# A change to a kernel

A Trainium2 kernel in raw Bass. Each change is traced through the code before it is run; then its result is given, and at the end why.

## The inputs

The reference program's inputs, by name, type and shape:

~~~text
x: float32 [3125, 256]
src: int32 [50000]
dst: int32 [50000]
edge_attr_64: float32 [50000, 64]
L0_gnn_W1: float32 [256, 256]
L0_gnn_b1: float32 [256]
L0_gnn_W2: float32 [256, 256]
L0_gnn_b2: float32 [256]
L0_gnn_W3: float32 [256, 256]
L0_gnn_b3: float32 [256]
L1_gnn_Wv: float32 [256, 256]
L1_gnn_bv: float32 [256]
L1_gnn_wq: float32 [256]
L1_gnn_bq: float32 []
L1_gnn_wk: float32 [256]
L1_gnn_bk: float32 []
L2_gnn_eps: float32 []
L2_gnn_ee_w1: float32 [64, 256]
L2_gnn_ee_b1: float32 [256]
L2_gnn_ee_w2: float32 [256, 256]
L2_gnn_ee_b2: float32 [256]
L2_gnn_w1: float32 [256, 1024]
L2_gnn_b1: float32 [1024]
L2_gnn_g1: float32 [1024]
L2_gnn_be1: float32 [1024]
L2_gnn_w2: float32 [1024, 1024]
L2_gnn_b2: float32 [1024]
L2_gnn_g2: float32 [1024]
L2_gnn_be2: float32 [1024]
L2_gnn_w3: float32 [1024, 256]
L2_gnn_b3: float32 [256]
L2_gnn_bn_g: float32 [256]
L2_gnn_bn_b: float32 [256]
L3_gnn_W1: float32 [256, 256]
L3_gnn_a1_src: float32 [256]
L3_gnn_a1_dst: float32 [256]
L3_gnn_b1: float32 [256]
L3_gnn_W2: float32 [256, 256]
L3_gnn_a2_src: float32 [256]
L3_gnn_a2_dst: float32 [256]
L3_gnn_b2: float32 [256]
~~~

## The kernel

This version passes the check below. Parts that the changes do not touch are left out, as marked.

~~~python
import numpy as np
from contextlib import ExitStack
import concourse.bass as bass
from concourse import mybir
F32 = mybir.dt.float32
F16 = mybir.dt.float16
BF16 = mybir.dt.bfloat16
I32 = mybir.dt.int32
U16 = mybir.dt.uint16
ALU = mybir.AluOpType
ACT = mybir.ActivationFunctionType
AX = mybir.AxisListType
N, D, E, EDIM, HID = 3125, 256, 50000, 64, 1024
P = 125
NB = N // P
NPAIR = E // (2 * P)
PAD = 128
LO = 2048.0
BIG = 1e30
LN_EPS = 1e-5
SLOPE = 0.2
GB = 5
NG = NB // GB
W, SUBS = 42, 3
NS = SUBS * NB
# ... lines 26 to 30 left out
def sb_of(nc, ctx):
    return lambda name, shape, dt: ctx.enter_context(nc.sbuf_tensor(name, shape, dt))
def sem_of(nc, ctx):
    def sem(name):
        TAKEN.append(nc.alloc_semaphore(name))
        return TAKEN[-1]
    return sem
# ... lines 38 to 43 left out
def stage_windows(nc, k, dst, srcT, dstT):
    with ExitStack() as ctx:
        sb, sem = sb_of(nc, ctx), sem_of(nc, ctx)
        H, T = NPAIR // 2, 4
# ... lines 48 to 64 left out
        s_in, s_tab, s_diag, s_row, s_win, s_out, s_ids = (sem(x) for x in (
            "w_in", "w_tables", "w_diag", "w_rows", "w_windows", "w_out", "w_ids"))
        rows = k.ps[0:NS, 0:2, 0:T * H].rearrange("p m (s h) -> p m s h", s=T)
        with nc.Block() as block:
# ... lines 69 to 161 left out
            def _(pe):
                pe.wait_ge(s_diag, 1)
                for m in range(2):
                    for s in range(T):
                        mm = pe.matmul(rows[:, m, s, :], ones[:, :], diag[:, m, s, :], start=(s == 0), stop=True,
                                       skip_group_check=True)
                mm.then_inc(s_row, 1)
def stage_edges(nc, k, eaT, ee_w1, ee_b1, x):
    SCALE = 16.0
    B_HI, B_LO = EDIM, 96
    FROM, MANY = range(2)
    HALF = 12
    with ExitStack() as ctx:
        sb, sem = sb_of(nc, ctx), sem_of(nc, ctx)
# ... lines 176 to 182 left out
        w_hi = sb("w_hi_e", [128, D], F16)
# ... lines 184 to 188 left out
        e_out = sb("e_out", [W, 2, SUBS, D + 1], F32)
        s_w, s_set, s_store, s_mstore, s_deg = (sem(x) for x in ("e_w", "e_set", "e_store", "e_mstore", "e_deg"))
        s_ea, s_fhi, s_fcopy, s_flo, s_mlp, s_r, s_hot, s_marks, s_acc, s_out_a, s_out_v, s_free, s_masks, s_mfree = (
# ... lines 192 to 198 stand in the diff
            return k.ps[0:W, 3 * h + 2, 64:64 + D + 1]
        def next_window(eng, regs, s):
            for n, reg in regs.items():
                eng.reg_load(reg, k.windows[0:1, 2 * s + n:2 * s + n + 1] if isinstance(s, int)
# ... lines 203 to 230 left out
        with nc.Block() as block:
            @block.sync
            def _(sp):
# ... lines 234 to 241 left out
                with sp.Fori(0, NS) as s:
# ... lines 243 to 245 left out
                    with sp.Fori(0, many) as _:
# ... lines 247 to 251 left out
                        sp.dma_start(ea[:, bass.ds(t % 2, 1)].rearrange("p a e -> p (a e)"),
                                     eaT[:, bass.ds(at_tile * P, 2 * P)]).then_inc(s_ea, 16)
                        sp.reg_add(done, done, 1)
                        sp.reg_add(tile, tile, 2)
                t = sp.snap(done)
                sp.wait_ge(s_flo, t + 1)
# ... lines 258 to 267 stand in the diff
                def body(b, side):
                    pool.wait_ge(s_out_a, b * SUBS + (SUBS + 2))
                    pool.wait_ge(s_out_v, b * SUBS + (SUBS + 2))
                    pool.sem_inc(s_seen, 1)
                    pool.dma_start(dram(k.a_dram, b), a_out[:, side].rearrange("p c n -> p (c n)")).then_inc(s_store, 16)
                    rows = dram(k.e_dram, b)
                    pool.dma_start(rows[0:2 * W].rearrange("(s p) d -> p s d", s=2), e_out[:, side, 0:2]).then_inc(s_store, 16)
# ... lines 275 to 280 stand in the diff
                    pool.wait_ge(s_mstore, b * 16 + 16)
                    pool.sem_inc(s_mfree, 1)
                body(0, 0)
# ... lines 284 to 290 stand in the diff
                dve.memset(w_in[EDIM:128, 1, :], 0.0)
                dve.drain().then_inc(s_set, 1)
                dve.memset(zero[:], 0.0)
                dve.memset(r[:, :, D:D + 1], SCALE)
# ... lines 295 to 317 left out
                def low_features():
                    t = dve.snap(done)
                    dve.wait_ge(s_fhi, t + 1)
                    dve.scalar_tensor_tensor(f_hilo[EDIM:128], slot_of(ea[EDIM:128], t), SCALE, f_hilo[EDIM:128], ALU.mult,
                                             ALU.subtract).then_inc(s_flo, 1)
# ... lines 323 to 402 left out
            def _(pe):
# ... lines 404 to 419 left out
                def body(s, h, part, b, side, half):
                    def visit(first):
# ... lines 422 to 434 left out
                        for i in range(2):
# ... lines 436 to 439 left out
                            mm.then_inc(s_used[i], 1)
                        pe.wait_ge(s_hot, t + 1)
                        pe.wait_ge(s_r, t + 1)
                        for i in range(2):
                            mm = pe.matmul(esum(h), dst_hot[:, i, :], r[:, i, :], start=False, stop=False,
                                           skip_group_check=True)
                        mm.then_inc(s_acc, 1)
# ... lines 447 to 457 left out
def at(s, lag, first=0):
    return not isinstance(s, int) or first <= s - lag < NB
def slot(s, lag, i):
    return (i - lag) % GB
BANK3 = (0, 1, 0, 1, 2)
def split(dve, hi, lo, x2048):
    dve.tensor_scalar(hi, x2048, 1.0 / LO, None, ALU.mult)
    dve.drain()
# ... lines 466 to 507 stand in the diff
    return t[:, bass.ds(b, 1), :].rearrange("p a n -> p (a n)")
def col(t, b):
    return t[:, b:b + 1] if isinstance(b, int) else t[:, bass.ds(b, 1)]
class Ring:
    def __init__(self, nc, ctx, name):
        self.tile = sb_of(nc, ctx)(name, [128, GB, N], F16)
        self.loaded = [sem_of(nc, ctx)(f"{name}{i}") for i in range(GB)]
        self.passes = 0
    def load(self, sp, k, i, b):
        src = k.a_dram[b] if isinstance(b, int) else k.a_dram[bass.ds(b, 1)].rearrange("a p n -> (a p) n")
        sp.dma_start(self.tile[:, i, :], src).then_inc(self.loaded[i], 16)
class Own:
    SCALE, TOP = 64.0, 256.0
    def __init__(self, nc, ctx, name, w, bias, rb1=None, eps=None):
        sb, sem = sb_of(nc, ctx), sem_of(nc, ctx)
        self.wt = sb(f"{name}_w", [128, 2, D], F32)
        self.brow = sb(f"{name}_bias", [P, D], F32)
        self.src = [w.rearrange("(h p) n -> p h n", h=2), row_bcast(bias, P, D)]
# ... lines 526 to 533 left out
        self.w_hi = sb(f"{name}_w_hi", [128, 2, D], F16)
        self.w_lo = sb(f"{name}_w_lo", [128, 2, D], F16)
        self.s_split = sem(f"{name}_split")
    def load(self, sp):
        for tile, src in zip(self.into, self.src):
            sp.dma_start(tile[:], src).then_inc(self.s_w, 16)
    def split(self, dve):
        dve.wait_ge(self.s_w, 16 * self.many)
        dve.tensor_scalar(self.w_hi[:], self.wt[:], self.SCALE, None, ALU.mult)
        dve.drain()
        dve.scalar_tensor_tensor(self.w_lo[:], self.wt[:], self.SCALE, self.w_hi[:], ALU.mult, ALU.subtract)
        dve.drain().then_inc(self.s_split, 1)
class Projection:
    def __init__(self, nc, ctx, name, w, bias, wq, wk, bq=None, bk=None):
        self.name, self.w, self.bias, self.wq, self.wk, self.bq, self.bk = name, w, bias, wq, wk, bq, bk
        sb = sb_of(nc, ctx)
# ... lines 550 to 556 left out
        sb = sb_of(nc, ctx)
# ... lines 558 to 560 left out
    def load(self, sp):
        sp.dma_start(self.wt[:, :, 0:D], self.w.rearrange("(h p) n -> p h n", h=2)).then_inc(self.s_w, 16)
        sp.dma_start(self.wqk[:, 0, :], row_bcast(self.wq, 128, D)).then_inc(self.s_w, 16)
        sp.dma_start(self.wqk[:, 1, :], row_bcast(self.wk, 128, D)).then_inc(self.s_w, 16)
        if self.bias is not None:
            sp.dma_start(self.brow[:], row_bcast(self.bias, P, D)).then_inc(self.s_w, 16)
            sp.dma_start(self.bqk[:, 0:1], row_bcast(self.bq, P, 1)).then_inc(self.s_w, 16)
            sp.dma_start(self.bqk[:, 1:2], row_bcast(self.bk, P, 1)).then_inc(self.s_w, 16)
# ... lines 569 to 588 left out
class MlpWeights:
    SCALE = 64.0
    MANY = 2 + HID // 128
    def __init__(self, nc, ctx, w):
        sb, sem = sb_of(nc, ctx), sem_of(nc, ctx)
        self.w1 = w["w1"].rearrange("(c p) n -> p c n", p=128)
        self.w2 = w["w2"].rearrange("(c p) n -> p c n", p=128)
        self.vectors = [w[v].rearrange("(c p) -> p c", p=128) for v in ("g1", "be1", "g2", "be2")]
        self.hi = sb("mw_hi", [128, self.MANY, HID], F16)
        self.lo = sb("mw_lo", [128, self.MANY, HID], F16)
        self.cols = sb("mw_cols", [128, 4, HID // 128], F32)
# ... lines 600 to 615 stand in the diff
        z = sb("z", [P, GB, D], F32)
        zmax = sb("zmax", [P, GB], F32)
        down = sb("down", [P, GB], F32)
        up = sb("up", [P, GB], F32)
        zt_hi = sb("zt_hi", [128, GB, 2, P], F16)
# ... lines 621 to 642 stand in the diff
                    for q in range(2):
                        sp.dma_start(staged[:, q], mw.w1[:, q]).then_inc(mw.s_in[q], 16)
# ... lines 645 to 746 stand in the diff
                    dve.tensor_scalar(zmax[:, i:i + 1], zmax[:, i:i + 1], 1e-30, None, ALU.max)
# ... lines 748 to 831 stand in the diff
        self.qmax = sb_of(nc, ctx)(f"{name}_qmax", [P, GB, P], F32)
        self.s_mask = [sem_of(nc, ctx)(f"{name}_mask{n}") for n in range(NG)]
        self.s_max = sem_of(nc, ctx)(f"{name}_max")
        self.counts = sb_of(nc, ctx)(f"{name}_counts", [128, NG, GB, GB * P], F16)
        self.s_cnt = [sem_of(nc, ctx)(f"{name}_cnt{n}") for n in range(NG)]
def piece(dram, g, n):
    src = dram[g * GB:(g + 1) * GB] if isinstance(g, int) else dram[bass.ds(g * GB, GB)]
    return src.rearrange("b p n -> p b n")[:, :, n * GB * P:(n + 1) * GB * P]
def stage_project(nc, k, name, mx, source, norm, pw):
    with ExitStack() as ctx:
        sb0, sem0 = sb_of(nc, ctx), sem_of(nc, ctx)
        sb = lambda n, s, d: sb0(f"{name}_{n}", s, d)
        sem = lambda n: sem0(f"{name}_{n}")
        wt, base, bias = pw.wt, pw.base, pw.bias
        if bias is not None:
            brow = pw.brow
# ... lines 848 to 851 left out
        s_x, s_tr, s_xt, s_y, s_h, s_var, s_root, s_shift, s_q, s_seen = (sem(x) for x in (
            "x", "tr", "xt", "y", "h", "var", "root", "shift", "q", "seen"))
        ps_t = [k.ps[:, m, 0:2 * P].rearrange("p (h n) -> p h n", h=2) for m in range(3)]
        ps_y = [k.ps[0:P, 3 + m, 0:D + 2] for m in range(3)]
        with nc.Block() as block:
            @block.sync
            def _(sp):
                for n in range(NG):
                    sp.dma_start(mx.masks[:, n], piece(k.m_dram, 0, n)).then_inc(mx.s_mask[n], 16)
                for n in range(NG):
                    sp.dma_start(mx.counts[:, n], piece(k.a_dram, 0, n)).then_inc(mx.s_cnt[n], 16)
                for n in range(NG):
                    sp.wait_ge(mx.s_max, GB * (n + 1) + 1)
                    sp.dma_start(mx.masks[:, n], piece(k.m_dram, 1, n)).then_inc(mx.s_mask[n], 16)
# ... lines 866 to 905 left out
            def _(dve):
# ... lines 907 to 912 left out
                def step(s, i, it=None):
# ... lines 914 to 920 left out
                    if at(s, 2):
                        b = s - 2
                        y = ps_y[BANK3[slot(s, 2, i)]]
                        dve.wait_ge(s_y, s - 1)
                        dve.scalar_tensor_tensor(blk(qk, b), y[:, D:D + 2], 1.0, base[:], ALU.mult,
                                                 ALU.add).then_inc(s_q, 1)
                        if bias is not None:
                            dve.tensor_tensor(blk(k.h, b)[:, 0:D], y[:, 0:D], brow[:], ALU.add).then_inc(s_h, 1)
# ... lines 929 to 950 left out
                for i in range(GB):
                    step(NB + i, i)
                dve.drain()
                for v, out in enumerate((k.q, k.kk)):
# ... lines 955 to 996 stand in the diff
    UNITS = (NB + 1) // 2
    with ExitStack() as ctx:
        sb0, sem0 = sb_of(nc, ctx), sem_of(nc, ctx)
        sb = lambda n, s, d: sb0(f"{name}_{n}", s, d)
        sem = lambda n: sem0(f"{name}_{n}")
        masks, qmax, s_mask, s_max = mx.masks, mx.qmax, mx.s_mask, mx.s_max
        counts, s_cnt = mx.counts, mx.s_cnt
        brow = sb("bias", [P, D], F32)
        top = sb("top", [P, GB], F32)
# ... lines 1006 to 1013 left out
        s_w, s_qmax, s_tr, s_rcol, s_bc, s_r, s_e, s_x, s_p, s_pv, s_out, s_set = (sem(v) for v in (
            "w", "qmax", "tr", "rcol", "bc", "r", "e", "x", "p", "pv", "out", "set"))
        s_relu = sem("relu")
        s_seen = sem("seen")
# ... lines 1018 to 1174 left out
                def turn(g):
                    pe.wait_ge(s_qmax, g + 1)
                    if not isinstance(g, int) or g >= 1:
                        pe.wait_ge(s_r, g)
                    many, one = spread(0)
                    for j in range(GB):
                        tr = pe.transpose(many[:, j, :] if j < 4 else one, qmax[:, j, :], k.ident[0:P, 0:P])
                    tr.then_inc(s_tr, 1)
# ... lines 1183 to 1206 left out
def stage_mlp(nc, k, w, mw):
    KH = HID // 128
    US, WS = 16.0, 64.0
    TOP = 256.0
    with ExitStack() as ctx:
        sb, sem = sb_of(nc, ctx), sem_of(nc, ctx)
# ... lines 1213 to 1218 left out
        rows = sb("m_rows", [P, 2, HID], F32)
# ... lines 1220 to 1230 left out
        mv = sb("m_mv", [P, 3, 2], F32)
# ... lines 1232 to 1234 left out
        s_w, s_in, s_tr0, s_ht = sem("m_w"), sem("m_in"), sem("m_tr0"), sem("m_ht")
        s_mm = [sem("m_mm1"), sem("m_mm2"), sem("m_mm3")]
        s_var = [sem("m_var1"), sem("m_var2"), sem("m_var3")]
        s_root = [sem("m_root1"), sem("m_root2"), sem("m_root3")]
        s_scale = [sem("m_scale1"), sem("m_scale2")]
        s_un = [sem("m_un1"), sem("m_un2")]
        s_tr = [sem("m_tr1"), sem("m_tr2")]
# ... lines 1242 to 1250 left out
        loops = sb("loops", [P, NB, P], F16)
# ... lines 1252 to 1313 left out
                def turn(l, b):
                    pe.wait_ge(s_un[l], b + 1)
                    for c in range(KH):
                        tr = pe.transpose(ps_u[:, c // 4, c % 4, :], un[:, l, c * 128:(c + 1) * 128], k.ident[0:P, 0:P])
                        if c % 4 == 3:
                            tr.then_inc(s_tr[l], 1)
# ... lines 1320 to 1548 left out
        sem = sem_of(nc, ctx)
        s_var, s_root, s_norm, s_store = sem("o_var"), sem("o_root"), sem("o_norm"), sem("o_store")
        rows = out.rearrange("(b p) d -> p b d", p=P)
        with nc.Block() as block:
            @block.scalar
            def _(act):
                act.wait_ge(s_var, 1)
                act.activation(k.rstd[:], k.rstd[:], ACT.Sqrt).then_inc(s_root, 1)
            @block.vector
            def _(dve):
                norm_factors(dve, k, s_var, s_root)
                for n in range(NG):
                    for b in range(n * GB, (n + 1) * GB):
                        norm_block(dve, k, blk(k.xs, b), b)
                    dve.drain().then_inc(s_norm, 1)
            @block.sync
            def _(sp):
                for n in range(NG):
                    sp.wait_ge(s_norm, n + 1)
                    sp.dma_start(rows[:, n * GB:(n + 1) * GB], groups_of(k.xs)[n]).then_inc(s_store, 16)
                sp.wait_ge(s_store, 16 * NG)
def program(nc, ins, outs):
    TAKEN.clear()
    with ExitStack() as ctx:
        sb = sb_of(nc, ctx)
        k = Core()
        k.ps = ctx.enter_context(nc.psum_tensor("ps", [128, 8, 512], F32))
        k.ident = sb("ident", [128, 128], F32)
        k.ident16 = sb("ident16", [P, P], F16)
        k.deg, k.deg1, k.dinv, k.dinv_lo, k.rstd, k.mean, k.q, k.kk, k.q_slope = (sb(v, [P, NB], F32) for v in (
            "deg", "deg1", "dinv", "dinv_lo", "rstd", "mean", "q", "kk", "q_slope"))
        k.xs = sb("xs", [P, NB, D], F32)
        k.stats = sb("stats", [P, NB, 6], F32)
        k.mv = sb("mv", [P, NB, 2], F32)
        k.windows_dram = nc.dram_tensor("windows_dram", (NS, 2), I32).ap()
        k.a_dram = nc.dram_tensor("a_dram", (NB, 128, N), F16).ap()
        k.m_dram = nc.dram_tensor("m_dram", (NB, 128, N), BF16).ap()
        k.e_dram = nc.dram_tensor("e_dram", (NB, P, D + 1), F32).ap()
# ... lines 1587 to 1598 left out
        p3 = Projection(nc, ctx, "p3", ins["L3_gnn_W1"], None, ins["L3_gnn_a1_src"], ins["L3_gnn_a1_dst"])
        p4 = Projection(nc, ctx, "p4", ins["L3_gnn_W2"], None, ins["L3_gnn_a2_src"], ins["L3_gnn_a2_dst"])
        first = ExitStack()
        p1 = Projection(nc, first, "p1", ins["L1_gnn_Wv"], ins["L1_gnn_bv"], ins["L1_gnn_wq"], ins["L1_gnn_wk"],
                        ins["L1_gnn_bq"], ins["L1_gnn_bk"])
        with ExitStack() as gcn:
            sbg = sb_of(nc, gcn)
# ... lines 1606 to 1615 stand in the diff
            mx = Maxima(nc, att, "m1")
            stage_project(nc, k, "p1", mx, k.xs, True, p1)
# ... lines 1618 to 1621 left out
        w = {v: ins["L2_gnn_" + v] for v in (
            "w1", "w2", "w3", "b1", "b2", "b3", "g1", "be1", "g2", "be2", "bn_g", "bn_b")}
        mw = MlpWeights(nc, mid, w)
        with ExitStack() as gin:
# ... lines 1626 to 1633 stand in the diff
        k.h = sb("h_att2", [P, NB, D + 1], F32)
        with ExitStack() as att:
# ... lines 1636 to 1648 left out
def kernel(**inputs):
# ... lines 1650 to 1658 left out
    ins = {n: nc.dram_tensor("in_" + n, v.shape, mybir.dt.from_np(v.dtype), kind="ExternalInput").ap()
# ... lines 1660 to 1664 left out
~~~

## The check

Each version is built for the chip and then run in the instruction-level simulator with its race detector on. The run must end, and the outputs must be finite and agree with the reference within bounds. A version can fail by a data race, a semaphore race, a deadlock, NaN or inf, wrong values, a read of memory that it has not written, or a refusal by the build. The simulator fills memory that was never written with NaN and refuses most reads of bytes that still belong to an earlier tile.

## Change 1, to the kernel above

~~~diff
--- before.py
+++ after.py
@@ -192,7 +192,7 @@
             sem(x) for x in ("e_ea", "e_fhi", "e_fcopy", "e_flo", "e_mlp", "e_r", "e_hot", "e_marks", "e_acc", "e_out_a",
                              "e_out_v", "e_free", "e_masks", "e_mfree"))
         s_used = [sem("e_used0"), sem("e_used1")]
-        s_seen, s_stored = sem("e_seen"), sem("e_stored")
+        s_seen = sem("e_seen")
         s_x = sem("e_x")
         mlp = k.ps[0:P, 6, :].rearrange("p (i f) -> p i f", i=2)
         def esum(h):
@@ -258,10 +258,6 @@
                 sp.wait_ge(s_fcopy, t + 1)
                 sp.wait_ge(s_ea, t * 16 + 16)
                 sp.dma_start(ea[:, bass.ds(t % 2, 1)].rearrange("p a e -> p (a e)"), eaT[:, 0:2 * P]).then_inc(s_ea, 16)
-                sp.wait_ge(s_stored, 1)
-                with nc.allow_non_contiguous_dma(reason="one column"):
-                    sp.dma_start(k.deg[:], k.e_dram[:, :, D].rearrange("b p -> p b")).then_inc(s_deg, 16)
-                sp.wait_ge(s_deg, 16)
             @block.gpsimd
             def _(pool):
                 pool.dma_start(k.xs[:], x.rearrange("(b p) d -> p b d", p=P)).then_inc(s_x, 16)
@@ -275,6 +271,8 @@
                     pool.dma_start(rows[2 * W:P], e_out[0:P - 2 * W, side, 2]).then_inc(s_store, 16)
                     pool.wait_ge(s_store, b * 48 + 48)
                     pool.sem_inc(s_free, 1)
+                    with nc.allow_non_contiguous_dma(reason="one column"):
+                        pool.dma_start(col(k.deg, b), rows[:, D:D + 1]).then_inc(s_deg, 16)
                     pool.wait_ge(s_masks, b + 2)
                     pool.sem_inc(s_seen, 1)
                     pool.dma_start(dram(k.m_dram, b), m_out[:]).then_inc(s_mstore, 16)
@@ -284,7 +282,7 @@
                 with pool.Fori(0, NB // 2) as it:
                     body(it * 2 + 1, 1)
                     body(it * 2 + 2, 0)
-                pool.sem_inc(s_stored, 1)
+                pool.wait_ge(s_deg, 16 * NB)
                 pool.wait_ge(s_x, 16)
             @block.vector
             def _(dve):
@@ -466,42 +464,6 @@
     return dve.scalar_tensor_tensor(lo, hi, -LO, x2048, ALU.mult, ALU.add)
 def groups_of(tile):
     return [tile[:, g * GB:(g + 1) * GB] for g in range(NG)]
-def stage_first_split(nc, k, ring, parts, owns):
-    with ExitStack() as ctx:
-        sb, sem = sb_of(nc, ctx), sem_of(nc, ctx)
-        g = sb("first_g", [P, NB, D], F32)
-        s_deg, s_root, s_g, s_hi = sem("f_deg"), sem("f_root"), sem("f_g"), sem("f_hi")
-        with nc.Block() as block:
-            @block.sync
-            def _(sp):
-                for i in range(GB):
-                    ring.load(sp, k, i, i)
-                for own in owns:
-                    own.load(sp)
-            @block.scalar
-            def _(act):
-                act.wait_ge(s_deg, 1)
-                act.activation(k.dinv[:], k.deg1[:], ACT.Sqrt).then_inc(s_root, 1)
-                for n, (src, out) in enumerate(zip(groups_of(g), groups_of(parts))):
-                    act.wait_ge(s_g, n + 1)
-                    act.mul(out[:, :, 0:D], src, 1.0 / LO).then_inc(s_hi, 1)
-            @block.vector
-            def _(dve):
-                dve.tensor_scalar(k.deg1[:], k.deg[:], 1.0, None, ALU.add).then_inc(s_deg, 1)
-                dve.wait_ge(s_root, 1)
-                dve.reciprocal(k.dinv[:], k.dinv[:])
-                dve.drain()
-                dve.tensor_scalar(k.dinv_lo[:], k.dinv[:], LO, None, ALU.mult)
-                dve.drain()
-                for n in range(NG + 1):
-                    if n < NG:
-                        scale = k.dinv_lo[:, n * GB:(n + 1) * GB].unsqueeze(2).to_broadcast([P, GB, D])
-                        dve.tensor_tensor(groups_of(g)[n], groups_of(k.xs)[n], scale, ALU.mult).then_inc(s_g, 1)
-                    if n >= 1:
-                        dve.wait_ge(s_hi, n)
-                        out = groups_of(parts)[n - 1]
-                        dve.scalar_tensor_tensor(out[:, :, D:2 * D], out[:, :, 0:D], -LO, groups_of(g)[n - 1],
-                                                 ALU.mult, ALU.add)
 def blk(t, b):
     if isinstance(b, int):
         return t[:, b, :]
@@ -600,16 +562,79 @@
         self.ymax = sb("mw_ymax", [P, NB], F32)
         self.s_in = [sem("mw_in0"), sem("mw_in1")]
         self.s_hi, self.s_lo, self.s_cols = sem("mw_hi"), sem("mw_lo"), sem("mw_cols")
-def stage_aggregate(nc, k, name, ring, last_pass, parts, finish, own, out_parts=None, mw=None, then=()):
-    gin = finish == "gin"
+def norm_factors(dve, k, s_var, s_root):
+    for b in range(NB):
+        dve.bn_aggr(k.mv[:, b, :], k.stats[:, b, :])
+    dve.drain()
+    dve.tensor_scalar(k.rstd[:], k.mv[:, :, 1], LN_EPS, None, ALU.add).then_inc(s_var, 1)
+    dve.tensor_copy(k.mean[:], k.mv[:, :, 0])
+    dve.wait_ge(s_root, 1)
+    dve.reciprocal(k.rstd[:], k.rstd[:])
+    dve.drain()
+def norm_block(dve, k, out, b):
+    return dve.tensor_scalar(out, blk(k.xs, b), col(k.mean, b), col(k.rstd, b), ALU.subtract, ALU.mult)
+def bank_of(i):
+    return i
+class Split:
+    def __init__(self, nc, ctx, name, normalise, scratch):
+        sem = sem_of(nc, ctx)
+        self.normalise, self.scratch = normalise, scratch
+        self.s_root, self.s_given, self.s_hi, self.s_g, self.s_lo, self.s_ready = (
+            sem(f"{name}_{v}") for v in ("root", "given", "hi", "g", "lo", "ready"))
+    def act(self, act, k, parts):
+        act.wait_ge(self.s_ready, 1)
+        root = k.rstd if self.normalise else k.dinv
+        act.activation(root[:], root[:] if self.normalise else k.deg1[:], ACT.Sqrt).then_inc(self.s_root, 1)
+        for n, out in enumerate(groups_of(parts)):
+            act.wait_ge(self.s_given, n + 1)
+            if not self.normalise:
+                act.mul(out[:, :, 0:D], self.scratch[n % 2], 1.0 / LO).then_inc(self.s_hi, 1)
+                continue
+            x = groups_of(k.xs)[n]
+            act.copy(out[:, :, 0:D], x).then_inc(self.s_hi, 1)
+            if n >= 2:
+                act.wait_ge(self.s_lo, (n - 1) * GB)
+            act.mul(self.scratch[n % 2], x, LO).then_inc(self.s_g, 1)
+    def dve_first(self, dve, k):
+        if self.normalise:
+            for b in range(NB):
+                dve.bn_aggr(k.mv[:, b, :], k.stats[:, b, :])
+            dve.drain()
+            dve.tensor_scalar(k.rstd[:], k.mv[:, :, 1], LN_EPS, None, ALU.add).then_inc(self.s_ready, 1)
+            dve.tensor_copy(k.mean[:], k.mv[:, :, 0])
+            dve.wait_ge(self.s_root, 1)
+            dve.reciprocal(k.rstd[:], k.rstd[:])
+        else:
+            dve.tensor_scalar(k.deg1[:], k.deg[:], 1.0, None, ALU.add).then_inc(self.s_ready, 1)
+            dve.wait_ge(self.s_root, 1)
+            dve.reciprocal(k.dinv[:], k.dinv[:])
+            dve.drain()
+            dve.tensor_scalar(k.dinv_lo[:], k.dinv[:], LO, None, ALU.mult)
+        dve.drain()
+    def dve_group(self, dve, k, parts, n):
+        if n < NG:
+            if self.normalise:
+                for b in range(n * GB, (n + 1) * GB):
+                    norm_block(dve, k, blk(k.xs, b), b)
+                dve.drain().then_inc(self.s_given, 1)
+            else:
+                scale = k.dinv_lo[:, n * GB:(n + 1) * GB].unsqueeze(2).to_broadcast([P, GB, D])
+                dve.tensor_tensor(self.scratch[n % 2], groups_of(k.xs)[n], scale, ALU.mult).then_inc(self.s_given, 1)
+        if n >= 1:
+            out = groups_of(parts)[n - 1]
+            dve.wait_ge(self.s_hi, n)
+            if self.normalise:
+                dve.wait_ge(self.s_g, n)
+            dve.scalar_tensor_tensor(out[:, :, D:2 * D], out[:, :, 0:D], -LO, self.scratch[(n - 1) % 2],
+                                     ALU.mult, ALU.add).then_inc(self.s_lo, GB)
+def stage_aggregate(nc, k, name, ring, passes, at_once, ahead, owns, mw=None, then=()):
+    gin = mw is not None
+    TAIL_A, TAIL_B, TAIL_C = 18, 21, 24
     with ExitStack() as ctx:
         sb0, sem0 = sb_of(nc, ctx), sem_of(nc, ctx)
         sb = lambda n, s, d: sb0(f"{name}_{n}", s, d)
         sem = lambda n: sem0(f"{name}_{n}")
         a_ring = ring.tile
-        before = ring.passes * NG * 16
-        ring.passes += 1
-        brow = own.brow
         for projection in then:
             projection.scratch(nc, ctx)
         z_lo = sb("z_lo", [P, 3, D], F32)
@@ -621,22 +646,30 @@
         zt_lo = sb("zt_lo", [128, GB, 2, P], F16)
         t = sb("t", [P, D], F32)
         g = sb("g", [P, D], F32)
-        s_agg, s_loop, s_zlo, s_top, s_zs, s_tr, s_zhi, s_ztlo, s_y, s_post = (sem(x) for x in (
-            "agg", "loop", "zlo", "top", "zs", "tr", "zhi", "ztlo", "y", "post"))
+        (s_agg, s_loop, s_zlo, s_top, s_zs, s_tr, s_zhi, s_ztlo, s_y, s_post, s_parts) = (
+            [sem(f"{x}{n}") for n in range(len(passes))]
+            for x in ("agg", "loop", "zlo", "top", "zs", "tr", "zhi", "ztlo", "y", "post", "parts"))
         ps_t = k.ps[:, 6, 0:2 * P].rearrange("p (h n) -> p h n", h=2)
         ps_y = k.ps[0:P, 7, 0:D]
         if gin:
             e_in = sb("e_in", [P, GB, D], F32)
             er = sb("er", [P, GB, D], F32)
-            rb1row, eps1 = own.rb1row, own.eps1
             s_e = [sem(f"e{i}") for i in range(GB)]
             s_er = sem("er")
             staged = sb("staged", [128, 2, HID], F32)
+            first_scratch = [z[:], er[:]]
+        else:
+            g_in = sb("g_in", [P, 2, GB, D], F32)
+            first_scratch = [g_in[:, 0], g_in[:, 1]]
+        prelude = Split(nc, ctx, f"{name}_split", gin, first_scratch)
+        rows_of = er if gin else z
         with nc.Block() as block:
             @block.sync
             def _(sp):
-                for projection in then:
-                    projection.load(sp)
+                for i in range(GB):
+                    ring.load(sp, k, i, i)
+                for own in owns:
+                    own.load(sp)
                 if gin:
                     for i in range(GB):
                         sp.dma_start(e_in[:, i, :], k.e_dram[i][:, 0:D]).then_inc(s_e[i], 16)
@@ -645,102 +678,137 @@
                     for n, v in enumerate(mw.vectors):
                         with nc.allow_non_contiguous_dma(reason="4 vectors of 1024"):
                             sp.dma_start(mw.cols[:, n, :], v).then_inc(mw.s_cols, 16)
-                with sp.Fori(1, NG) as it:
-                    for i in range(GB):
-                        b = it * GB + i
-                        sp.wait_ge(s_agg, it * GB + (i - GB + 1))
-                        ring.load(sp, k, i, b)
-                        if gin:
-                            sp.wait_ge(s_er, it * GB + (i - GB + 1))
-                            sp.dma_start(e_in[:, i, :], k.e_dram[bass.ds(b, 1), :, 0:D].rearrange("a p n -> (a p) n")).then_inc(s_e[i], 16)
-                        if gin and i >= 3:
-                            q = i - 3
-                            sp.wait_ge(mw.s_lo, it * 2 + (q - 1))
-                            sp.dma_start(staged[:, q], mw.w2[:, bass.ds(it * 2 + (q - 2), 1)].rearrange("p a n -> p (a n)")
-                                         ).then_inc(mw.s_in[q], 16)
+                for n in range(len(passes)):
+                    with sp.Fori(1, NG) as it:
+                        for i in range(GB):
+                            b = it * GB + i
+                            sp.wait_ge(s_agg[n], it * GB + (i - GB + 1))
+                            ring.load(sp, k, i, b)
+                            if gin:
+                                sp.wait_ge(s_er, it * GB + (i - GB + 1))
+                                sp.dma_start(e_in[:, i, :], k.e_dram[bass.ds(b, 1), :, 0:D].rearrange("a p n -> (a p) n")).then_inc(s_e[i], 16)
+                            if gin and i >= 3:
+                                q = i - 3
+                                sp.wait_ge(mw.s_lo, it * 2 + (q - 1))
+                                sp.dma_start(staged[:, q], mw.w2[:, bass.ds(it * 2 + (q - 2), 1)].rearrange("p a n -> p (a n)")
+                                             ).then_inc(mw.s_in[q], 16)
+                    if n < len(passes) - 1:
+                        for i in range(GB):
+                            sp.wait_ge(s_agg[n], NB - GB + i + 1)
+                            ring.load(sp, k, i, i)
                 if gin:
                     sp.wait_ge(mw.s_cols, 64)
-                if not last_pass:
-                    for i in range(GB):
-                        sp.wait_ge(s_agg, NB - GB + i + 1)
-                        ring.load(sp, k, i, i)
+            if then:
+                @block.gpsimd
+                def _(pool):
+                    for projection in then:
+                        projection.load(pool)
             @block.tensor
             def _(pe):
-                pe.wait_ge(own.s_split, 1)
-                def step(s, i, it=None):
-                    if at(s, 0):
-                        pe.wait_ge(s_loop, s + 1)
-                        bank = BANK3[i]
-                        for c in range(NB):
-                            mm = pe.matmul(k.ps[0:P, bank, :], a_ring[0:P, i, c * P:(c + 1) * P], parts[:, c, :],
-                                           start=(c == 0), stop=(c == NB - 1))
-                        mm.then_inc(s_agg, 1)
-                    if at(s, 1):
-                        j = slot(s, 1, i)
-                        src = er if gin else z
-                        pe.wait_ge(s_zs, s)
-                        if not isinstance(s, int) or s >= 2:
-                            pe.wait_ge(s_zhi, s - 1)
-                            pe.wait_ge(s_ztlo, s - 1)
-                        for h in range(2):
-                            tr = pe.transpose(ps_t[:, h, :], src[:, j, h * 128:(h + 1) * 128], k.ident[0:P, 0:P])
-                        tr.then_inc(s_tr, 1)
-                    if at(s, 2):
-                        j = slot(s, 2, i)
-                        pe.wait_ge(s_zhi, s - 1)
-                        pe.wait_ge(s_ztlo, s - 1)
-                        if not isinstance(s, int) or s >= 3:
-                            pe.wait_ge(s_post, s - 2)
-                        for h in range(2):
-                            for part_z, part_w in ((zt_hi, own.w_hi), (zt_hi, own.w_lo), (zt_lo, own.w_hi)):
-                                mm = pe.matmul(ps_y, part_z[:, j, h, :], part_w[:, h, :],
-                                               start=(h == 0 and part_z is zt_hi and part_w is own.w_hi),
-                                               stop=(h == 1 and part_z is zt_lo))
-                        mm.then_inc(s_y, 1)
-                for i in range(GB):
-                    step(i, i)
-                with pe.Fori(1, NG) as it:
-                    for i in range(GB):
-                        step(it * GB + i, i, it)
-                for i in range(2):
-                    step(NB + i, i)
+                def sums(n, s, i, first, end):
+                    parts = passes[n][0]
+                    if first == 0:
+                        pe.wait_ge(s_loop[n], s + 1)
+                    for c in range(first, end):
+                        mm = pe.matmul(k.ps[0:P, bank_of(i), :], a_ring[0:P, i, c * P:(c + 1) * P], parts[:, c, :],
+                                       start=(c == 0), stop=(c == NB - 1), skip_group_check=True)
+                    if end == NB:
+                        mm.then_inc(s_agg[n], 1)
+                def turn(n, s, i):
+                    pe.wait_ge(s_zs[n], s + 1)
+                    if not isinstance(s, int) or s >= 1:
+                        pe.wait_ge(s_zhi[n], s)
+                        pe.wait_ge(s_ztlo[n], s)
+                    for h in range(2):
+                        tr = pe.transpose(ps_t[:, h, :], rows_of[:, i, h * 128:(h + 1) * 128], k.ident[0:P, 0:P])
+                    tr.then_inc(s_tr[n], 1)
+                def weigh(n, s, i):
+                    own = owns[n]
+                    pe.wait_ge(s_zhi[n], s + 1)
+                    pe.wait_ge(s_ztlo[n], s + 1)
+                    if not isinstance(s, int) or s >= 1:
+                        pe.wait_ge(s_post[n], s)
+                    elif n >= 1:
+                        pe.wait_ge(s_post[n - 1], NB)
+                    for h in range(2):
+                        for part_z, part_w in ((zt_hi, own.w_hi), (zt_hi, own.w_lo), (zt_lo, own.w_hi)):
+                            mm = pe.matmul(ps_y, part_z[:, i, h, :], part_w[:, h, :],
+                                           start=(h == 0 and part_z is zt_hi and part_w is own.w_hi),
+                                           stop=(h == 1 and part_z is zt_lo))
+                    mm.then_inc(s_y[n], 1)
+                def opening(n, together):
+                    given = prelude.s_lo if n == 0 else s_parts[n - 1]
+                    def piece_of(first, end):
+                        pe.wait_ge(given, end)
+                        for s in range(together):
+                            sums(n, s, s, first, end)
+                    if n == 0:
+                        for m in range(NG):
+                            piece_of(m * GB, (m + 1) * GB)
+                    else:
+                        piece_of(0, TAIL_A)
+                        turn(n - 1, NB - 1, GB - 1)
+                        weigh(n - 1, NB - 2, GB - 2)
+                        piece_of(TAIL_A, TAIL_B)
+                        weigh(n - 1, NB - 1, GB - 1)
+                        piece_of(TAIL_B, TAIL_C)
+                        piece_of(TAIL_C, NB)
+                for n in range(len(passes)):
+                    together = at_once if n == 0 else ahead
+                    opening(n, together)
+                    pe.wait_ge(owns[n].s_split, 1)
+                    for s in range(together, GB):
+                        sums(n, s, s, 0, NB)
+                        for u in range(1 if s == together else s, s + 1):
+                            turn(n, u - 1, u - 1)
+                            if u >= 2:
+                                weigh(n, u - 2, u - 2)
+                    with pe.Fori(1, NG) as it:
+                        for i in range(GB):
+                            sums(n, it * GB + i, i, 0, NB)
+                            turn(n, it * GB + (i - 1), (i - 1) % GB)
+                            weigh(n, it * GB + (i - 2), (i - 2) % GB)
+                last = len(passes) - 1
+                turn(last, NB - 1, GB - 1)
+                weigh(last, NB - 2, GB - 2)
+                weigh(last, NB - 1, GB - 1)
             @block.scalar
             def _(act):
-                def step(s, i, it=0):
-                    if at(s, 0):
-                        act.wait_ge(s_agg, s + 1)
-                        act.mul(z_lo[:, BANK3[i], :], k.ps[0:P, BANK3[i], D:2 * D], 1.0 / LO).then_inc(s_zlo, 1)
-                    if at(s, 0):
-                        act.wait_ge(s_top, s + 1)
-                        rows = er if gin else z
-                        act.activation(rows[:, i, :], rows[:, i, :], ACT.Copy, scale=up[:, i:i + 1]).then_inc(s_zs, 1)
-                    if at(s, 1):
-                        act.wait_ge(s_tr, s)
-                        if not isinstance(s, int) or s >= GB + 1:
-                            act.wait_ge(s_y, s - GB)
-                        act.copy(zt_hi[:, slot(s, 1, i)], ps_t).then_inc(s_zhi, 1)
-                    if gin and it is not None and i in (1, 3):
-                        q = i // 2
-                        act.wait_ge(mw.s_in[q], it * 16 + 16)
-                        act.mul(blk(mw.hi, it * 2 + q), staged[:, q], mw.SCALE).then_inc(mw.s_hi, 1)
-                for i in range(GB):
-                    step(i, i)
-                with act.Fori(1, NG) as it:
+                prelude.act(act, k, passes[0][0])
+                for n in range(len(passes)):
+                    def step(s, i, it=0):
+                        if at(s, 0):
+                            act.wait_ge(s_agg[n], s + 1)
+                            act.mul(z_lo[:, BANK3[i], :], k.ps[0:P, bank_of(i), D:2 * D], 1.0 / LO).then_inc(s_zlo[n], 1)
+                            act.wait_ge(s_top[n], s + 1)
+                            act.activation(rows_of[:, i, :], rows_of[:, i, :], ACT.Copy, scale=up[:, i:i + 1]).then_inc(s_zs[n], 1)
+                        if at(s, 1):
+                            act.wait_ge(s_tr[n], s)
+                            if not isinstance(s, int) or s >= GB + 1:
+                                act.wait_ge(s_y[n], s - GB)
+                            act.copy(zt_hi[:, slot(s, 1, i)], ps_t).then_inc(s_zhi[n], 1)
+                        if gin and it is not None and i in (1, 3):
+                            q = i // 2
+                            act.wait_ge(mw.s_in[q], it * 16 + 16)
+                            act.mul(blk(mw.hi, it * 2 + q), staged[:, q], mw.SCALE).then_inc(mw.s_hi, 1)
                     for i in range(GB):
-                        step(it * GB + i, i, it)
-                step(NB, 0, None)
+                        step(i, i)
+                    with act.Fori(1, NG) as it:
+                        for i in range(GB):
+                            step(it * GB + i, i, it)
+                    step(NB, 0, None)
             @block.vector
             def _(dve):
-                own.split(dve)
-                if gin:
-                    dve.tensor_scalar(rb1row[:], rb1row[:], 0.0, None, ALU.max)
-                    dve.tensor_scalar(eps1[:], eps1[:], 1.0, None, ALU.add)
-                    dve.drain()
-                def loops(s, i, it):
-                    dve.wait_ge(ring.loaded[i], it * 16 + (before + 16))
+                def loops(n, s):
+                    if s >= NB:
+                        n, s = n + 1, s - NB
+                    if n == len(passes):
+                        return
+                    i = s % GB
+                    dve.wait_ge(ring.loaded[i], (n * NG + s // GB) * 16 + 16)
                     own_block = a_ring[0:P, i, s * P:(s + 1) * P]
-                    dve.tensor_tensor(own_block, own_block, k.ident16[:], ALU.add).then_inc(s_loop, 1)
-                def top(i, rows):
+                    dve.tensor_tensor(own_block, own_block, k.ident16[:], ALU.add).then_inc(s_loop[n], 1)
+                def top(n, i, rows):
                     dve.drain()
                     dve.tensor_reduce(zmax[:, i:i + 1], rows, AX.X, ALU.max, apply_absolute_value=True)
                     dve.drain()
@@ -748,84 +816,84 @@
                     dve.drain()
                     dve.reciprocal(up[:, i:i + 1], zmax[:, i:i + 1])
                     dve.drain()
-                    dve.tensor_scalar(up[:, i:i + 1], up[:, i:i + 1], own.TOP, None, ALU.mult).then_inc(s_top, 1)
-                def step(s, i, it=None):
-                    if at(s, 0):
-                        if s + 1 < NB:
-                            loops(s + 1, (i + 1) % GB, (s + 1) // GB)
+                    dve.tensor_scalar(up[:, i:i + 1], up[:, i:i + 1], Own.TOP, None, ALU.mult).then_inc(s_top[n], 1)
+                def step(n, s, i):
+                    finish, out_parts = passes[n][1:]
+                    own = owns[n]
+                    brow = own.brow
+                    if s < NB:
+                        loops(n, s + 3)
                         if gin:
-                            dve.wait_ge(s_e[i], 16 if it is None else it * 16 + 16)
-                            dve.tensor_tensor(er[:, i, :], e_in[:, i, :], rb1row[:], ALU.add).then_inc(s_er, 1)
-                        dve.wait_ge(s_zlo, s + 1)
-                        dve.tensor_tensor(z[:, i, :], k.ps[0:P, BANK3[i], 0:D], z_lo[:, BANK3[i], :], ALU.add)
-                        top(i, er[:, i, :] if gin else z[:, i, :])
-                    if at(s, 1):
-                        j = slot(s, 1, i)
-                        dve.wait_ge(s_zhi, s)
-                        if not isinstance(s, int) or s >= GB + 1:
-                            dve.wait_ge(s_y, s - GB)
-                        dve.tensor_tensor(zt_lo[:, j], ps_t, zt_hi[:, j], ALU.subtract).then_inc(s_ztlo, 1)
-                    if at(s, 2):
-                        b, j = s - 2, slot(s, 2, i)
+                            dve.wait_ge(s_e[i], (s // GB) * 16 + 16)
+                            dve.tensor_tensor(er[:, i, :], e_in[:, i, :], own.rb1row[:], ALU.add).then_inc(s_er, 1)
+                        dve.wait_ge(s_zlo[n], s + 1)
+                        dve.tensor_tensor(z[:, i, :], k.ps[0:P, bank_of(i), 0:D], z_lo[:, BANK3[i], :], ALU.add)
+                        top(n, i, rows_of[:, i, :])
+                    if 1 <= s <= NB:
+                        j = (i - 1) % GB
+                        dve.wait_ge(s_zhi[n], s)
+                        if s >= GB + 1:
+                            dve.wait_ge(s_y[n], s - GB)
+                        dve.tensor_tensor(zt_lo[:, j], ps_t, zt_hi[:, j], ALU.subtract).then_inc(s_ztlo[n], 1)
+                    if s >= 2:
+                        b, j = s - 2, (i - 2) % GB
                         if gin:
-                            dve.tensor_scalar(down[:, j:j + 1], zmax[:, j:j + 1], 1.0 / (own.SCALE * own.TOP), None, ALU.mult)
-                            dve.scalar_tensor_tensor(t[:], blk(k.xs, b), eps1[:, 0:1], z[:, j, :], ALU.mult, ALU.add)
+                            dve.tensor_scalar(down[:, j:j + 1], zmax[:, j:j + 1], 1.0 / (Own.SCALE * Own.TOP), None, ALU.mult)
+                            dve.scalar_tensor_tensor(t[:], blk(k.xs, b), own.eps1[:, 0:1], z[:, j, :], ALU.mult, ALU.add)
                             dve.drain()
                             dve.scalar_tensor_tensor(g[:], brow[:], col(k.deg1, b), t[:], ALU.mult, ALU.add)
                             dve.drain()
-                            dve.wait_ge(s_y, s - 1)
+                            dve.wait_ge(s_y[n], s - 1)
                             dve.scalar_tensor_tensor(blk(k.y, b), ps_y, down[:, j:j + 1], g[:], ALU.mult,
-                                                     ALU.add).then_inc(s_post, 1)
+                                                     ALU.add).then_inc(s_post[n], 1)
                             dve.drain()
                             dve.tensor_reduce(col(mw.ymax, b), blk(k.y, b), AX.X, ALU.max, apply_absolute_value=True)
                             return
-                        dve.scalar_tensor_tensor(down[:, j:j + 1], zmax[:, j:j + 1], 1.0 / (own.SCALE * own.TOP),
+                        dve.scalar_tensor_tensor(down[:, j:j + 1], zmax[:, j:j + 1], 1.0 / (Own.SCALE * Own.TOP),
                                                  col(k.dinv, b), ALU.mult, ALU.mult)
                         dve.drain()
-                        dve.wait_ge(s_y, s - 1)
+                        dve.wait_ge(s_y[n], s - 1)
                         dve.scalar_tensor_tensor(t[:], ps_y, down[:, j:j + 1], brow[:], ALU.mult,
-                                                 ALU.add).then_inc(s_post, 1)
+                                                 ALU.add).then_inc(s_post[n], 1)
                         dve.drain()
                         if finish == "gcn":
                             dve.tensor_scalar(g[:], t[:], 0.0, col(k.dinv_lo, b), ALU.max, ALU.mult)
                             dve.drain()
                             out = blk(out_parts, b)
                             split(dve, out[:, 0:D], out[:, D:2 * D], g[:])
+                            dve.drain().then_inc(s_parts[n], 1)
                         else:
                             dve.tensor_tensor(blk(k.xs, b), t[:], blk(k.xs, b), ALU.add)
                             dve.drain()
                             dve.bn_stats(blk(k.stats, b), blk(k.xs, b))
-                        dve.drain()
-                def low_weights(i, it=0):
+                            dve.drain()
+                def low_weights(it, i):
                     q = i // 2
                     dve.wait_ge(mw.s_hi, it * 2 + (q + 1))
                     dve.scalar_tensor_tensor(blk(mw.lo, it * 2 + q), staged[:, q], mw.SCALE, blk(mw.hi, it * 2 + q), ALU.mult,
                                              ALU.subtract).then_inc(mw.s_lo, 1)
-                loops(0, 0, 0)
-                for i in range(GB):
-                    step(i, i)
-                    if gin and i in (1, 3):
-                        low_weights(i)
-                for projection in then:
-                    projection.fold(dve)
-                for it in range(1, NG):
-                    for i in range(GB):
-                        step(it * GB + i, i, it)
-                        if gin and i in (1, 3):
-                            low_weights(i, it)
-                for i in range(2):
-                    step(NB + i, i)
-def norm_factors(dve, k, s_var, s_root):
-    for b in range(NB):
-        dve.bn_aggr(k.mv[:, b, :], k.stats[:, b, :])
-    dve.drain()
-    dve.tensor_scalar(k.rstd[:], k.mv[:, :, 1], LN_EPS, None, ALU.add).then_inc(s_var, 1)
-    dve.tensor_copy(k.mean[:], k.mv[:, :, 0])
-    dve.wait_ge(s_root, 1)
-    dve.reciprocal(k.rstd[:], k.rstd[:])
-    dve.drain()
-def norm_block(dve, k, out, b):
-    return dve.tensor_scalar(out, blk(k.xs, b), col(k.mean, b), col(k.rstd, b), ALU.subtract, ALU.mult)
+                prelude.dve_first(dve, k)
+                for m in range(NG + 1):
+                    prelude.dve_group(dve, k, passes[0][0], m)
+                    if m == 1:
+                        loops(0, 0)
+                        loops(0, 1)
+                        loops(0, 2)
+                owns[0].split(dve)
+                if gin:
+                    dve.tensor_scalar(owns[0].rb1row[:], owns[0].rb1row[:], 0.0, None, ALU.max)
+                    dve.tensor_scalar(owns[0].eps1[:], owns[0].eps1[:], 1.0, None, ALU.add)
+                    dve.drain()
+                for n in range(len(passes)):
+                    for s in range(NB + 2):
+                        step(n, s, s % GB)
+                        if gin and s % GB in (1, 3) and s < NB:
+                            low_weights(s // GB, s % GB)
+                        if s == 3 and n + 1 < len(passes):
+                            owns[n + 1].split(dve)
+                        if n == 1 and s == GB - 1:
+                            for projection in then:
+                                projection.fold(dve)
 class Maxima:
     def __init__(self, nc, ctx, name):
         self.masks = sb_of(nc, ctx)(f"{name}_masks", [128, NG, GB, GB * P], BF16)
@@ -955,42 +1023,6 @@
                     dve.tensor_copy(out[:], qk[:, :, v])
                 dve.drain()
                 dve.tensor_scalar(k.q_slope[:], k.q[:], SLOPE, None, ALU.mult)
-def stage_norm_split(nc, k, name, ring, parts, own):
-    with ExitStack() as ctx:
-        sem = lambda n: sem_of(nc, ctx)(f"{name}_{n}")
-        g = sb_of(nc, ctx)(f"{name}_g", [P, 2, GB, D], F32)
-        s_var, s_root, s_x, s_g, s_hi, s_lo = (sem(x) for x in ("var", "root", "x", "g", "hi", "lo"))
-        with nc.Block() as block:
-            @block.sync
-            def _(sp):
-                own.load(sp)
-                for i in range(GB):
-                    ring.load(sp, k, i, i)
-            @block.scalar
-            def _(act):
-                act.wait_ge(s_var, 1)
-                act.activation(k.rstd[:], k.rstd[:], ACT.Sqrt).then_inc(s_root, 1)
-                for n in range(NG):
-                    x, out = groups_of(k.xs)[n], groups_of(parts)[n]
-                    act.wait_ge(s_x, n + 1)
-                    act.copy(out[:, :, 0:D], x).then_inc(s_hi, 1)
-                    if n >= 2:
-                        act.wait_ge(s_lo, n - 1)
-                    act.mul(g[:, n % 2], x, LO).then_inc(s_g, 1)
-            @block.vector
-            def _(dve):
-                norm_factors(dve, k, s_var, s_root)
-                for n in range(NG + 1):
-                    if n < NG:
-                        for b in range(n * GB, (n + 1) * GB):
-                            norm_block(dve, k, blk(k.xs, b), b)
-                        dve.drain().then_inc(s_x, 1)
-                    if n >= 1:
-                        out = groups_of(parts)[n - 1]
-                        dve.wait_ge(s_hi, n)
-                        dve.wait_ge(s_g, n)
-                        dve.scalar_tensor_tensor(out[:, :, D:2 * D], out[:, :, 0:D], -LO, g[:, (n - 1) % 2],
-                                                 ALU.mult, ALU.add).then_inc(s_lo, 1)
 def stage_attention(nc, k, name, mx, finish, bias=None):
     GW = GB * P
     AHEAD, LEAD, E_SLOTS, P_SLOTS = 19, 7, 2, 4
@@ -1606,10 +1638,8 @@
             pa, pb = sbg("parts_a", [P, NB, 2 * D], F16), sbg("parts_b", [P, NB, 2 * D], F16)
             ring = Ring(nc, gcn, "a_ring")
             owns = [Own(nc, gcn, f"g{n}", ins[f"W{n}T"], ins[f"L0_gnn_b{n}"]) for n in (1, 2, 3)]
-            stage_first_split(nc, k, ring, pa, owns)
-            stage_aggregate(nc, k, "g1", ring, False, pa, "gcn", owns[0], out_parts=pb)
-            stage_aggregate(nc, k, "g2", ring, False, pb, "gcn", owns[1], out_parts=pa, then=[p1, p3, p4])
-            stage_aggregate(nc, k, "g3", ring, True, pa, "last", owns[2])
+            stage_aggregate(nc, k, "gcn", ring, [(pa, "gcn", pb), (pb, "gcn", pa), (pa, "last", None)], 3, 2, owns,
+                            then=[p1, p3, p4])
         recycle(nc)
         with ExitStack() as att:
             k.h = sb_of(nc, att)("h_att", [P, NB, D + 1], F32)
@@ -1626,8 +1656,7 @@
             pa = sb_of(nc, gin)("parts_c", [P, NB, 2 * D], F16)
             ring = Ring(nc, gin, "a_ring2")
             own = Own(nc, gin, "gi", ins["L2_gnn_ee_w2"], ins["L2_gnn_ee_b2"], ins["L2_gnn_ee_b1"], ins["L2_gnn_eps"])
-            stage_norm_split(nc, k, "p2", ring, pa, own)
-            stage_aggregate(nc, k, "gi", ring, True, pa, "gin", own, mw=mw)
+            stage_aggregate(nc, k, "gi", ring, [(pa, "gin", None)], 3, 2, [own], mw=mw)
         stage_mlp(nc, k, w, mw)
         mid.close()
         recycle(nc)
~~~

### Trace

1. Hunks in order.
 - Edges: `s_stored` is dropped. SP loses its wait, the one-column load of `k.deg` and its `s_deg` wait. Pool gains a load of `col(k.deg, b)` per block and a final `pool.wait_ge(s_deg, 16 * NB)`.
 - `stage_first_split` is removed.
 - `norm_factors` and `norm_block` move up. New: `bank_of` (banks 0 to 4) and `Split` (six semaphores, scratch).
 - `stage_aggregate` takes several passes: semaphores become lists per pass, plus `parts`; `g_in` [P,2,5,256] F32 is added. SP reloads the ring across passes. Projection loads move to Pool. PE gets `sums/turn/weigh/opening`; ACT and DVE loop over passes.
 - `stage_norm_split` is removed.
 - `program` makes one call for three GCN passes and one for GIN.

2. Degree column. For block b the three `s_store` DMAs add 48, and `pool.wait_ge(s_store, b * 48 + 48)` precedes the new read of `rows[:, D:D + 1]`. b=0 waits 48, b=12 waits 624, b=24 waits 1200. Can loads sharing `s_deg` confuse a wait? The only printed wait is for 400, the sum of all 25 loads, so an intermediate total cannot satisfy it. `s_free` precedes the load, but it frees `e_out`, whereas the load reads DRAM. Shapes are [125,1] to [125,1], F32 to F32, so there is no cast. SP's last prefetch into `ea` keeps its `s_ea` increment; its consumers are left out. The removed waits were on `s_stored` and `s_deg`, not on that prefetch's `s_ea`.

3. Prelude, GCN. Group n writes `scratch[n % 2]` on DVE and ACT reads it after `s_given`. Is scratch 1 overwritten by group 3 while ACT still reads group 1? `dve_group(2)` waits `s_hi` 2, so ACT is finished. DVE's own `scalar_tensor_tensor` reads group 1 immediately before group 3's `tensor_tensor` overwrites it, with no drain. This is write after read on one in-order engine. The Trainium skill's VectorE page says the next op does not start until the pipe empties; its warning concerns read after write. Its exception for unheld instructions leaves a small doubt about how strictly the checker treats this. The write-to-read direction passes through `s_given`, ACT and `s_hi`, so it is ordered.

4. Prelude, GIN. The scratch is `z[:]` and `er[:]`, both [P,5,256]. ACT group 2 waits `s_lo` at 5, meaning group 0's subtraction is done; group 4 waits for 15, meaning groups 0 to 2. DVE waits `s_g` before reading. Later DVE writes to `z` and `er` follow the drains in `owns[0].split`. The increment is `GB`=5 on a compute instruction. Every wait on it is a multiple of 5, so counts match. The skill's overview says compute semaphores increment by 1, while the semaphore rules say they can; whether 5 is accepted is a small unsettled point.

5. First opening. PE waits `s_lo` 5, 10, 15, 20, 25, and each time sums blocks 0, 1, 2 into banks 0, 1, 2. Do three open groups clear each other? `start` clears within one 2 KiB bank, and each output fills its own bank of 512 F32. `s_loop[0]` reaches 3 through `loops(0, 0..2)` after group 1, before any step needs PE. The three `s_agg` increments land in order 0, 1, 2.

6. Head of a pass, n=0. At s=3, `sums` needs `s_loop` 4, which DVE step 0 gives first thing. Then PE runs turn 0, turn 1, weigh 0, turn 2, weigh 1. Turn 2 needs `s_zs` 3, so DVE step 2 must reach its `top`: `loops(0,5)` needs slot 0's second load (`loaded[0]` 32), which SP issues after `s_agg` 1. Step 1 needed `s_zhi` 1, which turn 0 feeds. Weigh 1 needs `s_post` 1 from DVE step 2, which needs `s_y` 1 from weigh 0, already issued. No cycle. For n≥1 `together` is 2: after sums 2, `range(1, 3)` gives turn 0, turn 1, weigh 0; block 3 then continues with turn 2 and weigh 1. No block is skipped or doubled.

7. Middle trip, it=2, i=0, s=10: sums 10, turn 9, weigh 8. `s_loop` 11 comes from the start of DVE step 7. Turn 9 needs step 9's `top`; steps up to 8 need `s_y` 7, which is weigh 6 and already issued. Is bank 0 free of block 5's readers? DVE issued `loops(0,10)` in step 7, after step 5's read of bank 0 and its `top` drains, and that read waited on ACT's `s_zlo`. Both readers are therefore ordered before PE's write.

8. Pass boundary, n=0 to 1. DVE step 22 does `loops(1,0)`, waiting `loaded[0]` at (5+0)*16+16=96: one initial load, four loop loads, one tail load, six times 16. SP issues that after `s_agg[0]` 21. PE runs `piece_of(0, 18)` after `s_parts[0]` 18. Its second block needs `s_loop[1]` 2 from the start of step 23, which needs only weigh 20. Turn 24 needs `s_zs` 25 from step 24's `top`. Step 24 finishes on `s_y` 23, issued before the opening. Weigh 23 then needs `s_post` 23, available. `s_parts` 21 comes in step 22. Weigh 24 needs `s_post` 24, which step 25 posts after weigh 23. `s_parts` 24 also comes in step 25, and 25 in step 26 after weigh 24. The tail constants 18, 21, 24 therefore do not lock.

9. Buffers across that boundary, formerly separated by block ends. `zt_hi` slot 0 is rewritten by ACT at pass 1, s=1, without an `s_y` wait. Could weigh(0,20) still read it? ACT waits `s_tr[1]` 1, from a transpose issued after every weigh of pass 0; the skill's TensorE page says matmuls complete in program order. `zt_lo` follows through `s_zhi[1]`. Bank 6: weigh 24 already waited `s_zhi` and `s_ztlo` 25. Bank 7: `elif n >= 1` waits `s_post[n - 1]` NB.

10. Parts. Pass 1 writes `pa` from step 2; pass 0's reads of `pa` ended at `s_agg[0]` 25, which reached DVE through `s_zlo` 25. Pass 2 reads `pa` blocks only after `s_parts[1]`, incremented on the drain after `split`. `z_lo` slot reuse closes on ACT's `s_top` wait in the preceding step.

11. GIN look-ahead of three. DVE step 11 waits for ring block 14. SP first passes it=2, i=3, needing `s_er` 9 and `mw.s_lo` 3; DVE gave `s_lo` 3 after step 6 and `s_er` 9 in step 8. ACT and DVE weight splits keep `it * 16 + 16` and 2it+q+1. The single-pass tail runs turn 24, weigh 23, weigh 24.

12. Remaining. Pool's projection loads are F32 to F32 and `fold` still follows step 4 of the second pass. `owns[n + 1].split` at s=3 precedes its PE wait. Growth in the GCN stage is 10,240 bytes; printed tiles come to about 155 KB plus projections, clear of 208 KiB. Semaphores grow by a handful, with `recycle` after.

13. No fault found. The riskiest new access is the next pass's early sums over half-written parts and reused banks; `pe.wait_ge(given, end)` and `pe.wait_ge(s_loop[n], s + 1)` close it. Residual doubts are the undrained scratch rewrite of step 3 and the increment of 5. The forecast is a pass.

Verdict before the run: it passes the check (chance of passing: 80 in 100).

### Result

The version failed with a data race.

~~~text
RaceCondition: Single-core race (core 0)
WRITE(gcn_g_in) without proper synchronization with prior op READ(gcn_g_in) which is DVE instruction #2015, but this WRITE is only synchronized with DVE instructions through #2013.
Prior Instruction I-6910 : DVE TensorScalarPtr out=[dt.float16@parts_a_set+256:[[12800, 125], [512, 5], [1, 256]]] in=[dt.float16@parts_a_set:[[12800, 125], [512, 5], [1, 256]], -2048, dt.float32@gcn_g_in_set:[[2560, 125], [1, 1280]]] op0=AluOpType.mult reverse0=False op1=AluOpType.add reverse1=False apply_transpose=False is_tensor_scalar_addr=False is_scalar_tensor_tensor=True is_tensor_tensor_scan=False negate_second_output=False  update:S[gcn_split_lo]+=5
Current Instruction I-6917 : DVE TensorTensor out=[dt.float32@gcn_g_in_set:[[2560, 125], [1, 1280]]] in=[dt.float32@xs_set+2560:[[6400, 125], [1, 1280]], dt.float32@dinv_lo_set+10:[[25, 125], [1, 5], [0, 256]]] op=AluOpType.mult  update:S[gcn_split_given]++1
~~~

## Trying a fix

Step 3 named this undrained rewrite of scratch. I-6910 is group 0's subtraction in `dve_group(1)`; I-6917 is group 2's product, `xs+2560`, in `dve_group(2)`. `s_hi` covers only the first product, likely #2013, leaving reader #2015 uncovered. Groups 3 and 4 repeat it.

~~~diff
--- before.py
+++ after.py
@@ -619,4 +619,6 @@
                 dve.drain().then_inc(self.s_given, 1)
             else:
+                if n >= 2:
+                    dve.drain()
                 scale = k.dinv_lo[:, n * GB:(n + 1) * GB].unsqueeze(2).to_broadcast([P, GB, D])
                 dve.tensor_tensor(self.scratch[n % 2], groups_of(k.xs)[n], scale, ALU.mult).then_inc(self.s_given, 1)
~~~

The drain completes the subtraction of group n - 2 before group n overwrites the same scratch half, for n = 2, 3 and 4. ACT's read is already covered by `s_hi`. The GIN branch has ACT wait on `s_lo` before its rewrite. No count or space changes and no wait is added, so no deadlock can follow. The risk is a second race at a pass boundary or in left-out lines, which this early stop hid. Chance of passing: 83 in 100.

The patched version passed the check.

The pass confirms that completing group n - 2's subtraction before its scratch half is refilled ends the reported race, and no second fault appeared; the patched version was not run on a chip. The patch cures the fault. For n = 2 the drain also waits for the three `loops` additions, which the fault did not require. Calling the product #2013 remains a reading, marked likely; the message does not identify that instruction. No other printed place needs the same mend.

## Why change 1 failed

The rule is the race detector's: DVE program order is not synchronisation, even for write after read. Before the change `g` in `stage_first_split` was `[P, NB, D]`, so no slot was refilled there. Chip harm is not run and not settled. The Trainium skill's VectorE page says the pipe empties between ops but lets an op that is not held start earlier; its stale results are read after write only, and one intervening op removed those.

The trace in hindsight. Step 3 went wrong. It saw the hazard on scratch 1, "with no drain", and then excused it: "This is write after read on one in-order engine." It assumed that DVE order satisfies the checker, and leaned on a page whose exception it mentioned itself. It also tested only groups 1 and 3; groups 0 and 2 meet the fault first, with the three `loops` operations between.

The printed code gave the signal. In the normalised branch ACT has `act.wait_ge(self.s_lo, (n - 1) * GB)` before refilling scratch; the other branch increments `s_lo`, yet in the failing version DVE had neither a wait on it nor a drain before the refill. The removed `stage_norm_split` also refilled two slots, and there ACT had `act.wait_ge(s_lo, n - 1)`.

Step 4's doubt over an increment of 5 was needless for the check: the patched version keeps it. Step 13's "No fault found" was wrong, and it ranked the early sums above this rewrite.

To carry over. When a buffer comes to be refilled, as when a full-size one becomes a two-slot scratch, find for each refill a wait or drain that proves the slot's last read complete, even when reader and writer are both on VectorE; this race detector does not accept program order for it.
